# A change to a kernel

A Trainium2 kernel in Tile for eight cores. Each change is traced through the code before it is run; then its result is given, and at the end why.

## The inputs

From the reference program:

~~~python
kernel_name = 'mk_decoder_preln_d1_seqx_r2_d578eb'
~~~

The reference program's inputs, by name, type and shape, before any split over the cores:

~~~text
x: bfloat16 [8, 512, 512]
ctx_1024: bfloat16 [8, 512, 512]
L0_attn_W_attn: bfloat16 [512, 1536]
L0_attn_b_attn: bfloat16 [1536]
L0_attn_W_proj: bfloat16 [512, 512]
L0_attn_b_proj: bfloat16 [512]
L0_attn_q_gamma: bfloat16 [32]
L0_attn_q_beta: bfloat16 [32]
L0_attn_k_gamma: bfloat16 [32]
L0_attn_k_beta: bfloat16 [32]
L0_xattn_Wq: bfloat16 [512, 512]
L0_xattn_bq: bfloat16 [512]
L0_xattn_Wk: bfloat16 [512, 512]
L0_xattn_bk: bfloat16 [512]
L0_xattn_Wv: bfloat16 [512, 512]
L0_xattn_bv: bfloat16 [512]
L0_xattn_Wo: bfloat16 [512, 512]
L0_xattn_bo: bfloat16 [512]
L0_ffn_w_gate: bfloat16 [2048, 512]
L0_ffn_w_up: bfloat16 [2048, 512]
L0_ffn_w_down: bfloat16 [512, 2048]
~~~

## The kernel

This version passes the check below. Lines that stand in the diff are not repeated here, as marked.

~~~python
# ... lines 1 to 3 stand in the diff
DT = mybir.dt
F32, BF16, FP16 = DT.float32, DT.bfloat16, DT.float16
ALU = mybir.AluOpType
AF = mybir.ActivationFunctionType
AX = mybir.AxisListType
MESH = ("core_a", "core_b", "hbm")
# ... lines 10 to 91 stand in the diff
        V.tensor_copy(gbf[:], gb[:])
        V.tensor_scalar(gbf[:, 0:2], gbf[:, 0:2], SCALE, None, ALU.mult)
        bqs = cp.tile([P, 4], F32, name="bqs")
        V.tensor_scalar(bqs[:], colf[:, 8:12], SCALE, None, ALU.mult)
        def ln_stats(src):
            st = sp.tile([P, 6], F32, name="st")
            V.bn_stats(st[:], src)
            mv = sp.tile([P, 2], F32, name="mv")
            V.bn_aggr(mv[:], st[:])
            rs = sp.tile([P, 2], F32, name="rs")
            V.tensor_scalar(rs[:, 0:1], mv[:, 1:2], EPS, None, ALU.add)
# ... lines 103 to 114 stand in the diff
            h = wp.tile([P, D], BF16, name="h")
            S.activation(h[:], x_sb[:, t], AF.Identity, bias=rs[:, 1:2], scale=rs[:, 0:1])
# ... lines 117 to 295 stand in the diff
            V.tensor_scalar(qb[:], q16[:], -1536.0, None, ALU.add)
            qbT = fp.tile([P, NC, P], BF16, name="qbT")
            transpose_tile(qbT[:], qb[:], NC)
# ... lines 299 to 312 stand in the diff
            V.tensor_scalar(am2[:, 0:1], am2[:, 0:1], 1e-5, 1.0 / 127, ALU.max, ALU.mult)
            V.reciprocal(am2[:, 1:2], am2[:, 0:1])
            V.tensor_tensor(am2[:, 2:3], wscale[:, 2:3], am2[:, 0:1], ALU.mult)
            g16 = fp.tile([P, INNER], FP16, name="g16")
            V.tensor_scalar(g16[:], gu[:], am2[:, 1:2], 1536.0, ALU.mult, ALU.add)
            gq = fp.tile([P, INNER], BF16, name="gq")
# ... lines 319 to 331 stand in the diff
~~~

## The check

Each version is built for the chip and then run in the instruction-level simulator with its race detector on. The run must end, and the outputs must be finite and agree with the reference within bounds. A version can fail by a data race, a semaphore race, a deadlock, NaN or inf, wrong values, a read of memory that it has not written, or a refusal by the build. The simulator fills memory that was never written with NaN and refuses most reads of bytes that still belong to an earlier tile. Tile gives a tile its slot at its first write; tiles of one tag take their slots in the order in which the code first writes them, while other ready work may be reordered; a deadlock over slots is found when the kernel is built.

## Change 1, to the kernel above

~~~diff
--- before.py
+++ after.py
@@ -1,3 +1,4 @@
+import contextlib
 import concourse.bass as bass
 import concourse.tile as tile
 from concourse import mybir
@@ -10,82 +11,102 @@
 P, T, D, H, HD, INNER = 128, 512, 512, 16, 32, 2048
 NT = T // P
 NC = D // P
+UH = 8
+NU = NT * H // UH
+NCH = 8
 EPS = 1e-5
 NEG = -1e30
 CAUSAL = -1e9
 SCALE = HD ** -0.5
+GROUPS = [list(range(8))]
 def input_shard_spec():
-    return {"x": (MESH, None, None), "ctx_1024": (MESH, None, None)}
+    return {
+        "x": (MESH, None, None),
+        "ctx_1024": (MESH, None, None),
+        "L0_ffn_w_gate": (MESH, None),
+        "L0_ffn_w_up": (MESH, None),
+        "L0_ffn_w_down": (None, MESH),
+    }
 def kernel(tc, ins, outs):
     nc = tc.nc
     out = outs[0]
-    x_in, ctx_in = ins["x"], ins["ctx_1024"]
     V, S, G, PE = nc.vector, nc.scalar, nc.gpsimd, nc.tensor
-    import contextlib
     with contextlib.ExitStack() as es:
         cp = es.enter_context(tc.sbuf_pool(name="const", bufs=1))
         wp = es.enter_context(tc.sbuf_pool(name="work", bufs=2))
         sp = es.enter_context(tc.sbuf_pool(name="small", bufs=4))
-        ps_s = es.enter_context(tc.psum_pool(name="ps_s", bufs=2))
-        ps_t = es.enter_context(tc.psum_pool(name="ps_t", bufs=2))
-        ps_m = es.enter_context(tc.psum_pool(name="ps_m", bufs=2))
+        ps_a = es.enter_context(tc.psum_pool(name="ps_a", bufs=2))
+        ps_b = es.enter_context(tc.psum_pool(name="ps_b", bufs=2))
+        ps_d = es.enter_context(tc.psum_pool(name="ps_d", bufs=2))
+        ps_o = es.enter_context(tc.psum_pool(name="ps_o", bufs=1))
+        ps_m = es.enter_context(tc.psum_pool(name="ps_m", bufs=1))
         pro_stack = contextlib.ExitStack()
         pro = pro_stack.enter_context(tc.sbuf_pool(name="pro", bufs=1))
+        wide = [False]
+        turn = [0]
+        def pm(shape, dtype=F32):
+            if not wide[0]:
+                return ps_m.tile(shape, dtype, name="m")
+            turn[0] += 1
+            pool, nm = ((ps_a, "a"), (ps_b, "b"), (ps_a, "a"), (ps_b, "b"), (ps_m, "m"))[turn[0] % 5]
+            return pool.tile(shape, dtype, name=nm)
         x_sb = cp.tile([P, NT, D], BF16, name="x_sb")
-        nc.sync.dma_start(out=x_sb[:], in_=x_in[0].rearrange("(t p) d -> p t d", p=P))
+        xr = ins["x"][0].rearrange("(t p) d -> p t d", p=P)
+        nc.sync.dma_start(out=x_sb[:, 0:2], in_=xr[:, 0:2])
+        nc.sync.dma_start(out=x_sb[:, 2:4], in_=xr[:, 2:4])
         wattn = pro.tile([P, NC, 3 * D], BF16, name="wattn")
-        nc.scalar.dma_start(out=wattn[:], in_=ins["L0_attn_W_attn"][:, :].rearrange("(c p) o -> p c o", p=P))
-        wproj = cp.tile([P, NC, D], BF16, name="wproj")
-        nc.scalar.dma_start(out=wproj[:], in_=ins["L0_attn_W_proj"][:, :].rearrange("(c p) o -> p c o", p=P))
+        war = ins["L0_attn_W_attn"][:, :].rearrange("(c p) o -> p c o", p=P)
+        for c in range(NC):
+            nc.scalar.dma_start(out=wattn[:, c], in_=war[:, c])
         ctxT = pro.tile([P, NC, T], BF16, name="ctxT")
-        nc.sync.dma_start_transpose(out=ctxT[:], in_=ctx_in[0])
+        nc.sync.dma_start_transpose(out=ctxT[:], in_=ins["ctx_1024"][0])
         wT = {}
         for n in ("Wk", "Wv", "Wq", "Wo"):
             wT[n] = (pro if n in ("Wk", "Wv") else cp).tile([P, NC, D], BF16, name="wT" + n)
             nc.sync.dma_start_transpose(out=wT[n][:], in_=ins["L0_xattn_" + n][:, :])
-        wgT = cp.tile([P, NC, INNER], BF16, name="wgT")
-        wuT = cp.tile([P, NC, INNER], BF16, name="wuT")
-        wdT = cp.tile([P, INNER // P, D], BF16, name="wdT")
-        nc.sync.dma_start_transpose(out=wgT[:], in_=ins["L0_ffn_w_gate"][:, :])
-        nc.sync.dma_start_transpose(out=wuT[:], in_=ins["L0_ffn_w_up"][:, :])
-        nc.sync.dma_start_transpose(out=wdT[:], in_=ins["L0_ffn_w_down"][:, :])
+        wl = pro.tile([P, 3, 1024], BF16, name="wl")
+        nc.sync.dma_start_transpose(out=wl[:, 0].rearrange("p (c o) -> p c o", c=NC), in_=ins["L0_ffn_w_gate"][:, :])
+        nc.sync.dma_start_transpose(out=wl[:, 1].rearrange("p (c o) -> p c o", c=NC), in_=ins["L0_ffn_w_up"][:, :])
+        nc.sync.dma_start_transpose(out=wl[:, 2].rearrange("p (c o) -> p c o", c=2), in_=ins["L0_ffn_w_down"][:, :])
         rows = {}
-        for n, w in (("L0_attn_b_attn", D), ("L0_attn_b_proj", D), ("L0_xattn_bv", D), ("L0_xattn_bo", D)):
-            rows[n] = cp.tile([1, w], BF16, name="row" + n)
-            nc.scalar.dma_start(out=rows[n][:], in_=ins[n][ins[n].shape[0] - w:].unsqueeze(0))
         colb = cp.tile([P, 16], BF16, name="colb")
+        gb = cp.tile([P, 4], BF16, name="gb")
         with nc.allow_non_contiguous_dma(reason="bias columns"):
-            nc.scalar.dma_start(out=colb[:, 0:8], in_=ins["L0_attn_b_attn"][0:2 * D].rearrange("(c p) -> p c", p=P))
-            nc.scalar.dma_start(out=colb[:, 8:12], in_=ins["L0_xattn_bq"][:].rearrange("(c p) -> p c", p=P))
-            nc.scalar.dma_start(out=colb[:, 12:16], in_=ins["L0_xattn_bk"][:].rearrange("(c p) -> p c", p=P))
-            gb = cp.tile([P, 4], BF16, name="gb")
+            nc.gpsimd.dma_start(out=colb[:, 0:8], in_=ins["L0_attn_b_attn"][0:2 * D].rearrange("(c p) -> p c", p=P))
             for j, n in enumerate(("q_gamma", "q_beta", "k_gamma", "k_beta")):
                 for r in range(4):
                     nc.gpsimd.dma_start(out=gb[r * HD:(r + 1) * HD, j:j + 1], in_=ins["L0_attn_" + n][:].unsqueeze(1))
-        ident = cp.tile([P, P], BF16, name="ident")
-        G.memset(ident[:], 0.0)
+            nc.gpsimd.dma_start(out=colb[:, 8:12], in_=ins["L0_xattn_bq"][:].rearrange("(c p) -> p c", p=P))
+            nc.gpsimd.dma_start(out=colb[:, 12:16], in_=ins["L0_xattn_bk"][:].rearrange("(c p) -> p c", p=P))
+        for n in ("L0_attn_b_attn", "L0_attn_b_proj", "L0_xattn_bv", "L0_xattn_bo"):
+            rows[n] = cp.tile([1, D], BF16, name="row" + n)
+            nc.scalar.dma_start(out=rows[n][:], in_=ins[n][ins[n].shape[0] - D:].unsqueeze(0))
+        wproj = cp.tile([P, NC, D], BF16, name="wproj")
+        nc.scalar.dma_start(out=wproj[:], in_=ins["L0_attn_W_proj"][:, :].rearrange("(c p) o -> p c o", p=P))
+        def const(shape, dtype, name, value):
+            t = cp.tile(shape, dtype, name=name)
+            V.memset(t[:], value)
+            return t
+        neghalf = const([P, 1], F32, "neghalf", -0.5)
+        eps_col = const([P, 1], F32, "eps_col", EPS)
+        ident = const([P, P], BF16, "ident", 0.0)
         G.affine_select(out=ident[:], in_=ident[:], compare_op=ALU.not_equal, fill=1.0, base=0, pattern=[[-1, P]], channel_multiplier=1)
-        cmask = cp.tile([P, P], BF16, name="cmask")
-        G.memset(cmask[:], 0.0)
+        cmask = const([P, P], BF16, "cmask", 0.0)
         G.affine_select(out=cmask[:], in_=cmask[:], compare_op=ALU.is_ge, fill=CAUSAL, base=0, pattern=[[-1, P]], channel_multiplier=1)
-        ones_row = cp.tile([1, P], BF16, name="ones_row")
-        G.memset(ones_row[:], 1.0)
-        ones_bf = cp.tile([P, P], BF16, name="ones_bf")
-        G.memset(ones_bf[:], 1.0)
-        ones_f = cp.tile([P, P], F32, name="ones_f")
-        G.memset(ones_f[:], 1.0)
-        neghalf = cp.tile([P, 1], F32, name="neghalf")
-        G.memset(neghalf[:], -0.5)
-        hmask = cp.tile([P, 4], F32, name="hmask")
-        G.memset(hmask[:], 1.0)
+        ones_row = const([1, P], BF16, "ones_row", 1.0)
+        ones_bf = const([P, P], BF16, "ones_bf", 1.0)
+        ones_f = const([P, P], F32, "ones_f", 1.0)
+        hmask = const([P, 4], F32, "hmask", 1.0)
         G.affine_select(out=hmask[:], in_=hmask[:], compare_op=ALU.is_ge, fill=0.0, base=0, pattern=[[-HD, 4]], channel_multiplier=1)
         G.affine_select(out=hmask[:], in_=hmask[:], compare_op=ALU.is_ge, fill=0.0, base=HD - 1, pattern=[[HD, 4]], channel_multiplier=-1)
-        blk = cp.tile([P, P], BF16, name="blk")
-        V.memset(blk[:], 1.0 / HD)
+        blk = const([P, P], BF16, "blk", 1.0 / HD)
         V.tensor_tensor(blk[:].rearrange("p (a b) -> p a b", a=4), blk[:].rearrange("p (a b) -> p a b", a=4),
                         hmask[:].unsqueeze(2).to_broadcast([P, 4, HD]), ALU.mult)
         cen = cp.tile([P, P], BF16, name="cen")
         V.tensor_tensor(cen[:], ident[:], blk[:], ALU.subtract)
+        tgt = cp.tile([P, UH, 8], F32, name="tgt")
+        for j in range(8):
+            V.memset(tgt[:, :, j:j + 1], float(2 * (31 - j) - T))
         colf = cp.tile([P, 16], F32, name="colf")
         V.tensor_copy(colf[:], colb[:])
         gbf = cp.tile([P, 4], F32, name="gbf")
@@ -103,12 +124,13 @@
             G.tensor_tensor(rs[:, 0:1], rs[:, 0:1], neghalf[:], ALU.pow)
             V.tensor_scalar(rs[:, 1:2], mv[:, 0:1], rs[:, 0:1], -1.0, ALU.mult, ALU.mult)
             return rs
-        def transpose_tile(dst, src, n):
+        def transpose_tile(dst, src, n, copy=None):
             for a in range(0, n, 4):
-                pt = ps_m.tile([P, 4, P], BF16, name="m")
+                pt = pm([P, 4, P], BF16)
                 for c in range(4):
                     PE.transpose(pt[:, c], src[:, (a + c) * P:(a + c + 1) * P], ident[:])
-                S.copy(dst[:, a:a + 4], pt[:])
+                (copy or S.copy)(dst[:, a:a + 4], pt[:])
+        wide[0] = True
         hT = pro.tile([P, NC, T], BF16, name="hT")
         for t in range(NT):
             rs = ln_stats(x_sb[:, t])
@@ -117,179 +139,221 @@
             transpose_tile(hT[:, :, t * P:(t + 1) * P], h[:], NC)
         qT = cp.tile([P, 4, T], BF16, name="qT")
         kpad = cp.tile([P, H, T], BF16, name="kpad")
-        for b in range(8):
-            pq = ps_m.tile([P, T], F32, name="m")
+        for b in (0, 4, 1, 5, 2, 6, 3, 7):
+            pq = pm([P, T])
             for c in range(NC):
                 PE.matmul(pq[:], wattn[:, c, b * P:(b + 1) * P], hT[:, c], start=c == 0, stop=c == NC - 1)
             raw = pro.tile([P, T], BF16, name="qraw", bufs=2)
-            S.activation(raw[:], pq[:], AF.Identity, bias=colf[:, b:b + 1])
-            pc = ps_s.tile([P, T], F32, name="s")
+            V.tensor_scalar(raw[:], pq[:], colf[:, b:b + 1], None, ALU.add)
+            pc = ps_d.tile([P, T], F32, name="d")
             PE.matmul(pc[:], cen[:], raw[:], start=True, stop=True)
-            qc = pro.tile([P, T], BF16, name="qc", bufs=2)
-            S.copy(qc[:], pc[:])
             sq = pro.tile([P, T], BF16, name="sq", bufs=2)
-            V.tensor_tensor(sq[:], qc[:], qc[:], ALU.mult)
-            pv = ps_m.tile([P, T], F32, name="m")
+            S.activation(sq[:], pc[:], AF.Square)
+            pv = pm([P, T])
             PE.matmul(pv[:], blk[:], sq[:], start=True, stop=True)
-            ve = pro.tile([P, T], F32, name="ve", bufs=2)
-            V.tensor_scalar(ve[:], pv[:], EPS, None, ALU.add)
-            S.activation(ve[:], ve[:], AF.Ln)
-            rst = pro.tile([P, T], BF16, name="rst", bufs=2)
-            S.activation(rst[:], ve[:], AF.Exp, scale=-0.5)
-            V.tensor_tensor(rst[:], qc[:], rst[:], ALU.mult)
+            lnv = pro.tile([P, T], F32, name="lnv", bufs=2)
+            S.activation(lnv[:], pv[:], AF.Ln, bias=eps_col[:])
+            S.activation(lnv[:], lnv[:], AF.Exp, scale=-0.5)
             j = 0 if b < 4 else 2
+            qn = pro.tile([P, T], BF16, name="qn", bufs=2)
+            V.scalar_tensor_tensor(qn[:], pc[:], gbf[:, j:j + 1], lnv[:], ALU.mult, ALU.mult)
             if b < 4:
-                V.tensor_scalar(qT[:, b], rst[:], gbf[:, j:j + 1], gbf[:, j + 1:j + 2], ALU.mult, ALU.add)
+                V.tensor_scalar(qT[:, b], qn[:], gbf[:, j + 1:j + 2], None, ALU.add)
             else:
-                kt = pro.tile([P, T], BF16, name="kt", bufs=2)
-                V.tensor_scalar(kt[:], rst[:], gbf[:, j:j + 1], gbf[:, j + 1:j + 2], ALU.mult, ALU.add)
+                V.tensor_scalar(qn[:], qn[:], gbf[:, j + 1:j + 2], None, ALU.add)
                 for r in range(4):
-                    G.tensor_scalar(kpad[:, (b - 4) * 4 + r], kt[:], hmask[:, r:r + 1], 1.0, ALU.mult, ALU.mult)
+                    G.tensor_scalar(kpad[:, (b - 4) * 4 + r], qn[:], hmask[:, r:r + 1], 1.0, ALU.mult, ALU.mult)
         vaug = cp.tile([P, NT, H, HD + 1], BF16, name="vaug")
         G.memset(vaug[:, :, :, HD:HD + 1], 1.0)
         for t in range(NT):
-            pv = ps_m.tile([P, D], F32, name="m")
+            pv = pm([P, D])
             for c in range(NC):
                 PE.matmul(pv[:], hT[:, c, t * P:(t + 1) * P], wattn[:, c, 2 * D:], start=c == 0, stop=False)
             PE.matmul(pv[:], ones_row[:], rows["L0_attn_b_attn"][:], start=False, stop=True)
-            S.copy(vaug[:, t, :, 0:HD], pv[:].rearrange("p (h d) -> p h d", h=H))
+            V.tensor_copy(vaug[:, t, :, 0:HD], pv[:].rearrange("p (h d) -> p h d", h=H))
         xkpad = cp.tile([P, H, T], BF16, name="xkpad")
         for b in range(4):
-            pk = ps_m.tile([P, T], F32, name="m")
+            pk = pm([P, T])
             for c in range(NC):
                 PE.matmul(pk[:], wT["Wk"][:, c, b * P:(b + 1) * P], ctxT[:, c], start=c == 0, stop=c == NC - 1)
-            kt = pro.tile([P, T], BF16, name="kt", bufs=2)
+            kt = pro.tile([P, T], BF16, name="qn", bufs=2)
             S.activation(kt[:], pk[:], AF.Identity, bias=colf[:, 12 + b:13 + b])
             for r in range(4):
                 G.tensor_scalar(xkpad[:, b * 4 + r], kt[:], hmask[:, r:r + 1], 1.0, ALU.mult, ALU.mult)
         xvaug = cp.tile([P, NT, H, HD + 1], BF16, name="xvaug")
         G.memset(xvaug[:, :, :, HD:HD + 1], 1.0)
         for t in range(NT):
-            pv = ps_m.tile([P, D], F32, name="m")
+            pv = pm([P, D])
             for c in range(NC):
                 PE.matmul(pv[:], ctxT[:, c, t * P:(t + 1) * P], wT["Wv"][:, c], start=c == 0, stop=False)
             PE.matmul(pv[:], ones_row[:], rows["L0_xattn_bv"][:], start=False, stop=True)
-            S.copy(xvaug[:, t, :, 0:HD], pv[:].rearrange("p (h d) -> p h d", h=H))
+            V.tensor_copy(xvaug[:, t, :, 0:HD], pv[:].rearrange("p (h d) -> p h d", h=H))
+        wscale = cp.tile([P, 8], F32, name="wscale")
+        wall = cp.tile([P, 8, 3, 1024], BF16, name="wall")
+        parts = cp.tile([P, 4], F32, name="wparts")
+        V.memset(parts[:], 0.0)
+        for wi in range(3):
+            junk = pro.tile([P, 1024], BF16, name="junk")
+            S.activation(junk[:], wl[:, wi], AF.Abs, accum_out=parts[:, wi:wi + 1])
+        allp = cp.tile([P, 8, 4], F32, name="allp")
+        with tc.collective(replica_groups=GROUPS, shared_outs=[allp[:]], sems=1) as cc:
+            cc.remote_dma_broadcast_einops(allp[:], parts[:], remote_sem=cc.sems[0], repeat="R p f -> S p R f")
+            cc.wait_inc(cc.sems[0], 16, acquire=[allp[:]])
+        tot = cp.tile([P, 4], F32, name="wtot")
+        V.tensor_reduce(tot[:], allp[:].rearrange("p r f -> p f r"), AX.X, ALU.add)
+        pt = pm([P, 4])
+        PE.matmul(pt[:, 0:3], ones_f[:], tot[:, 0:3], start=True, stop=True)
+        V.tensor_scalar(wscale[:, 0:3], pt[:, 0:3], 1.0 / (D * INNER), 1e-5, ALU.mult, ALU.max)
+        V.reciprocal(wscale[:, 3:6], wscale[:, 0:3])
+        wt = wl
+        for wi in range(3):
+            G.tensor_scalar(wt[:, wi], wl[:, wi], wscale[:, 3 + wi:4 + wi], 192.0, ALU.mult, ALU.add)
+            G.tensor_scalar(wt[:, wi], wt[:, wi], 193.0, 191.0, ALU.min, ALU.max)
+            G.tensor_scalar(wt[:, wi], wt[:, wi], -192.0, 1.0, ALU.add, ALU.mult)
+        with tc.collective(replica_groups=GROUPS, shared_outs=[wall[:]], sems=1) as cc:
+            cc.remote_dma_broadcast_einops(wall[:].rearrange("p r a b -> p r (a b)"), wt[:].rearrange("p a b -> p (a b)"),
+                                           remote_sem=cc.sems[0], repeat="R p f -> S p R f")
+            cc.wait_inc(cc.sems[0], 16, acquire=[wall[:]])
+        wide[0] = False
         pro_stack.close()
         fp = es.enter_context(tc.sbuf_pool(name="ffn", bufs=1))
-        wq = {}
-        wscale = cp.tile([P, 8], F32, name="wscale")
-        def prep_ffn_weights():
-            parts = cp.tile([P, 12], F32, name="wparts")
-            flat = {}
-            for wi, w in enumerate((wgT, wuT, wdT)):
-                flat[wi] = w[:].rearrange("p a b -> p (a b)")
-                for k in range(4):
-                    junk = fp.tile([P, INNER], BF16, name="junk")
-                    S.activation(junk[:], flat[wi][:, k * INNER:(k + 1) * INNER], AF.Abs, accum_out=parts[:, wi * 4 + k:wi * 4 + k + 1])
-            tot = cp.tile([P, 3], F32, name="wtot")
-            V.tensor_reduce(tot[:], parts[:].rearrange("p (a b) -> p a b", a=3), AX.X, ALU.add)
-            pt = ps_m.tile([P, 4], F32, name="m")
-            PE.matmul(pt[:, 0:3], ones_f[:], tot[:], start=True, stop=True)
-            V.tensor_scalar(wscale[:, 0:3], pt[:, 0:3], 1.0 / (D * INNER), 1e-5, ALU.mult, ALU.max)
-            V.reciprocal(wscale[:, 3:6], wscale[:, 0:3])
-            for wi, n in enumerate("gud"):
-                wq[n] = (wgT, wuT, wdT)[wi]
-                for k in range(4):
-                    for hh in range(2):
-                        sl = slice(k * INNER + hh * 1024, k * INNER + hh * 1024 + 1024)
-                        o = flat[wi][:, sl]
-                        a = fp.tile([P, 1024], BF16, name="wqa", bufs=2)
-                        G.tensor_scalar(a[:], flat[wi][:, sl], wscale[:, 3 + wi:4 + wi], 192.0, ALU.mult, ALU.add)
-                        G.tensor_scalar(a[:], a[:], 193.0, 191.0, ALU.min, ALU.max)
-                        G.tensor_scalar(o, a[:], -192.0, 1.0, ALU.add, ALU.mult)
-        def attend(i, qTs, kp, va, nk, mask_of, heads_per=2):
-            o_ps = [ps_m.tile([P, 8, HD + 1], F32, name="m") for _ in range(2)]
-            for h0 in range(0, H, heads_per):
-                st = ps_t.tile([P, heads_per, 4, P], F32, name="st")
-                for hh in range(heads_per):
-                    h = h0 + hh
-                    diag, extra = mask_of(h)
-                    for j in range(nk):
-                        o = st[:, hh, j]
-                        PE.matmul(o, kp[:, h, j * P:(j + 1) * P], qTs(h // 4), start=True, stop=False)
-                        ex = extra(j)
-                        PE.matmul(o, ones_bf[:], diag, start=False, stop=ex is None)
-                        if ex is not None:
-                            PE.matmul(o, ex, ident[:], start=False, stop=True)
-                pT = wp.tile([P, heads_per, 4, P], BF16, name="pT")
-                S.activation(pT[:, :, 0:nk], st[:, :, 0:nk], AF.Exp)
-                for hh in range(heads_per):
-                    h = h0 + hh
-                    for j in range(nk):
-                        PE.matmul(o_ps[h // 8][:, h % 8], pT[:, hh, j], va[:, j, h], start=j == 0, stop=j == nk - 1)
-            o = wp.tile([P, H, HD], BF16, name="o")
-            for g in range(2):
-                rec = sp.tile([P, 8, 1], F32, name="rec")
-                V.reciprocal(rec[:], o_ps[g][:, :, HD:HD + 1])
-                V.tensor_tensor(o[:, g * 8:(g + 1) * 8], o_ps[g][:, :, 0:HD], rec[:].to_broadcast([P, 8, HD]), ALU.mult)
+        gath = fp.tile([P, 2, 8, D], BF16, name="gath")
+        outr = out.rearrange("r (t p) d -> t p r d", p=P)
+        x1s, xqs, x2s, osb = {}, {}, {}, {}
+        def normalize(o, o_ps):
+            rec = sp.tile([P, 8, 1], F32, name="rec")
+            V.reciprocal(rec[:], o_ps[:, :, HD:HD + 1])
+            V.tensor_tensor(o, o_ps[:, :, 0:HD], rec[:].to_broadcast([P, 8, HD]), ALU.mult)
+        def project(o, w, brow):
             oT = wp.tile([P, NC, P], BF16, name="oT")
             transpose_tile(oT[:], o[:].rearrange("p h d -> p (h d)"), NC)
-            return oT
-        def project(oT, w, brow):
-            pp = ps_m.tile([P, D], F32, name="m")
+            pp = pm([P, D])
             for c in range(NC):
                 PE.matmul(pp[:], oT[:, c], w[:, c], start=c == 0, stop=False)
             PE.matmul(pp[:], ones_row[:], brow[:], start=False, stop=True)
             return pp
-        gath = cp.tile([P, 2, 8, D], BF16, name="gath")
-        outr = out.rearrange("r (t p) d -> t p r d", p=P)
-        for i in range(NT):
+        def phase_self(i):
             nk = i + 1
             mx = sp.tile([P, H], F32, name="mx")
-            def self_mask(h, i=i, nk=nk, mx=mx):
-                s = ps_s.tile([P, T], F32, name="s")
-                PE.matmul(s[:, 0:nk * P], qT[:, h // 4, i * P:(i + 1) * P], kpad[:, h, 0:nk * P], start=True, stop=False)
+            o = wp.tile([P, H, HD], BF16, name="o")
+            for h in range(H):
+                if h % 8 == 0:
+                    o_ps = ps_o.tile([P, 8, HD + 1], F32, name="o_ps")
+                s = ps_a.tile([P, T], F32, name="a")
+                PE.matmul(s[:, 0:nk * P], qT[:, h // 4, i * P:nk * P], kpad[:, h, 0:nk * P], start=True, stop=False)
                 PE.matmul(s[:, i * P:nk * P], ident[:], cmask[:], start=False, stop=True)
                 V.tensor_reduce(mx[:, h:h + 1], s[:, 0:nk * P], AX.X, ALU.max)
                 dg = wp.tile([P, P], BF16, name="dg", bufs=4)
                 G.tensor_scalar(dg[:], ident[:], mx[:, h:h + 1], -1.0, ALU.mult, ALU.mult)
-                return dg[:], (lambda j: cmask[:] if j == i else None)
-            oT = attend(i, lambda b: qT[:, b, i * P:(i + 1) * P], kpad, vaug, nk, self_mask)
-            pp = project(oT, wproj, rows["L0_attn_b_proj"])
-            x1 = wp.tile([P, D], F32, name="x1")
+                st = ps_d.tile([P, 4, P], F32, name="d")
+                for j in range(nk):
+                    PE.matmul(st[:, j], kpad[:, h, j * P:(j + 1) * P], qT[:, h // 4, i * P:nk * P], start=True, stop=False)
+                    PE.matmul(st[:, j], ones_bf[:], dg[:], start=False, stop=j != i)
+                    if j == i:
+                        PE.matmul(st[:, j], cmask[:], ident[:], start=False, stop=True)
+                pT = wp.tile([P, 4, P], BF16, name="pT", bufs=2)
+                S.activation(pT[:, 0:nk], st[:, 0:nk], AF.Exp)
+                for j in range(nk):
+                    PE.matmul(o_ps[:, h % 8], pT[:, j], vaug[:, j, h], start=j == 0, stop=j == nk - 1)
+                if h % 8 == 7:
+                    normalize(o[:, h - 7:h + 1], o_ps)
+            pp = project(o, wproj, rows["L0_attn_b_proj"])
+            x1 = wp.tile([P, D], F32, name="x1", bufs=4)
             V.tensor_tensor(x1[:], pp[:], x_sb[:, i], ALU.add)
             rs = ln_stats(x1[:])
             h2 = wp.tile([P, D], BF16, name="h")
-            S.activation(h2[:], x1[:], AF.Identity, bias=rs[:, 1:2], scale=rs[:, 0:1])
+            G.tensor_scalar(h2[:], x1[:], rs[:, 0:1], rs[:, 1:2], ALU.mult, ALU.add)
             h2T = wp.tile([P, NC, P], BF16, name="h2T")
             transpose_tile(h2T[:], h2[:], NC)
-            xq = wp.tile([P, 4, P], BF16, name="xq")
-            pq = ps_m.tile([P, 4, P], F32, name="m")
+            xq = wp.tile([P, 4, P], BF16, name="xq", bufs=3)
+            pq = pm([P, 4, P])
             for b in range(4):
                 for c in range(NC):
                     PE.matmul(pq[:, b], wT["Wq"][:, c, b * P:(b + 1) * P], h2T[:, c], start=c == 0, stop=c == NC - 1)
             for b in range(4):
                 S.activation(xq[:, b], pq[:, b], AF.Identity, bias=bqs[:, b:b + 1], scale=SCALE)
-            def top_mask(h, xq=xq):
-                s = ps_s.tile([P, T], F32, name="s")
-                PE.matmul(s[:], xq[:, h // 4], xkpad[:, h], start=True, stop=True)
-                y = wp.tile([P, T], F32, name="y")
-                t8 = sp.tile([P, 4, 8], F32, name="t8")
-                src = s
-                for r in range(4):
-                    V.max(t8[:, r], src[:])
-                    V.match_replace(y[:], t8[:, r], src[:], NEG)
-                    src = y
-                pen = wp.tile([P, T], BF16, name="pen")
-                V.tensor_scalar(pen[:], y[:], NEG / 2, NEG, ALU.is_gt, ALU.mult)
-                dg = wp.tile([P, P], BF16, name="dg", bufs=4)
-                G.tensor_scalar(dg[:], ident[:], t8[:, 0, 0:1], -1.0, ALU.mult, ALU.mult)
-                return dg[:], (lambda j: pen[:, j * P:(j + 1) * P])
-            oT = attend(i, lambda b: xq[:, b], xkpad, xvaug, NT, top_mask)
-            pp = project(oT, wT["Wo"], rows["L0_xattn_bo"])
-            x2 = wp.tile([P, D], F32, name="x2")
-            V.tensor_tensor(x2[:], pp[:], x1[:], ALU.add)
-            if i == 0:
-                prep_ffn_weights()
+            x1s[i], xqs[i] = x1, xq
+        piv, mneg, cnts, y8s, thr, ops = {}, {}, {}, {}, {}, {}
+        cands = {}
+        def scores(pool, nm, u, k):
+            h = (u % 2) * UH + k
+            s = pool.tile([P, T], F32, name=nm)
+            PE.matmul(s[:], xqs[u // 2][:, h // 4], xkpad[:, h], start=True, stop=True)
+            return s
+        def cand(u, k):
+            if k == 0:
+                cands[u] = wp.tile([P, UH, NCH, 8], F32, name="cands")
+            s = scores(ps_a, "a", u, k)
+            for c in range(NCH):
+                V.max(cands[u][:, k, c], s[:, c * (T // NCH):(c + 1) * (T // NCH)])
+        def pivot(u):
+            t24 = wp.tile([P, UH, 3, 8], F32, name="t24")
+            for k in range(UH):
+                src = cands[u][:, k].rearrange("p c e -> p (c e)")
+                for r in range(3):
+                    V.max(t24[:, k, r], src)
+                    if r < 2:
+                        V.match_replace(src, t24[:, k, r], src, NEG)
+            piv[u] = sp.tile([P, UH], F32, name="piv")
+            mneg[u] = sp.tile([P, UH], F32, name="mneg")
+            hi = sp.tile([P, UH], F32, name="hi")
+            u24 = t24[:, :, 2, 7]
+            V.tensor_scalar(hi[:], u24, -1.0 - 2.0 ** -20, None, ALU.mult)
+            V.scalar_tensor_tensor(piv[u][:], u24, -1.0 + 2.0 ** -20, hi[:], ALU.mult, ALU.max)
+            V.tensor_scalar(mneg[u][:], t24[:, :, 0, 0], -1.0, None, ALU.mult)
+            cnts[u] = sp.tile([P, UH], F32, name="cnt")
+            y8s[u] = wp.tile([P, UH, 8], F32, name="y8")
+        def below(u, k):
+            h = (u % 2) * UH + k
+            s = ps_b.tile([P, T], F32, name="b")
+            PE.matmul(s[:], xqs[u // 2][:, h // 4], xkpad[:, h], start=True, stop=False, skip_group_check=True)
+            sg = wp.tile([P, T], BF16, name="sgn", bufs=4)
+            S.activation(sg[:], s[:], AF.Sign, bias=piv[u][:, k:k + 1], accum_out=cnts[u][:, k:k + 1])
+            pen = wp.tile([P, T], BF16, name="pen", bufs=4)
+            G.tensor_scalar(pen[:], sg[:], 1.0, NEG, ALU.add, ALU.mult)
+            PE.matmul(s[:], ident[:], pen[:], start=False, stop=True, skip_group_check=True)
+            V.max(y8s[u][:, k], s[:])
+        def threshold(u):
+            oh = wp.tile([P, UH, 8], F32, name="oh")
+            V.tensor_tensor(oh[:], cnts[u][:].unsqueeze(2).to_broadcast([P, UH, 8]), tgt[:], ALU.is_equal)
+            V.tensor_tensor(oh[:], oh[:], y8s[u][:], ALU.mult)
+            thr[u] = sp.tile([P, UH], F32, name="thr")
+            V.tensor_reduce(thr[u][:], oh[:], AX.X, ALU.add)
+        def attend(u, k):
+            h = (u % 2) * UH + k
+            i = u // 2
+            if k == 0:
+                ops[u] = ps_o.tile([P, UH, HD + 1], F32, name="o_ps")
+                if i not in osb:
+                    osb[i] = wp.tile([P, H, HD], BF16, name="ox")
+            s = scores(ps_b, "b", u, k)
+            lack = wp.tile([P, T], BF16, name="sgn", bufs=4)
+            S.activation(lack[:], s[:], AF.Relu, bias=thr[u][:, k:k + 1], scale=-1.0)
+            pen = wp.tile([P, T], BF16, name="pen", bufs=4)
+            G.tensor_scalar(pen[:], lack[:], NEG, mneg[u][:, k:k + 1], ALU.mult, ALU.add)
+            st = ps_d.tile([P, 4, P], F32, name="d")
+            for j in range(4):
+                PE.matmul(st[:, j], xkpad[:, h, j * P:(j + 1) * P], xqs[i][:, h // 4], start=True, stop=False)
+                PE.matmul(st[:, j], pen[:, j * P:(j + 1) * P], ident[:], start=False, stop=True)
+            pT = wp.tile([P, 4, P], BF16, name="pT", bufs=2)
+            S.activation(pT[:], st[:], AF.Exp)
+            for j in range(4):
+                PE.matmul(ops[u][:, k], pT[:, j], xvaug[:, j, h], start=j == 0, stop=j == 3)
+            if k == UH - 1:
+                normalize(osb[i][:, h - 7:h + 1], ops[u])
+        def phase_ffn(i):
+            pp = project(osb[i], wT["Wo"], rows["L0_xattn_bo"])
+            x2 = fp.tile([P, D], F32, name="x2")
+            V.tensor_tensor(x2[:], pp[:], x1s[i][:], ALU.add)
             rs = ln_stats(x2[:])
             h3 = fp.tile([P, D], F32, name="h3")
-            S.activation(h3[:], x2[:], AF.Identity, bias=rs[:, 1:2], scale=rs[:, 0:1])
+            G.tensor_scalar(h3[:], x2[:], rs[:, 0:1], rs[:, 1:2], ALU.mult, ALU.add)
             am = sp.tile([P, 4], F32, name="am")
             V.tensor_reduce(am[:, 0:1], h3[:], AX.X, ALU.max, apply_absolute_value=True)
             V.tensor_scalar(am[:, 0:1], am[:, 0:1], 1e-5, 1.0 / 127, ALU.max, ALU.mult)
             V.reciprocal(am[:, 1:2], am[:, 0:1])
-            V.tensor_scalar(am[:, 2:4], wscale[:, 0:2], am[:, 0:1], None, ALU.mult)
+            V.tensor_scalar(am[:, 2:3], wscale[:, 0:1], am[:, 0:1], 0.5, ALU.mult, ALU.mult)
+            V.tensor_scalar(am[:, 3:4], wscale[:, 1:2], am[:, 0:1], am[:, 2:3], ALU.mult, ALU.mult)
             q16 = fp.tile([P, D], FP16, name="q16")
             V.tensor_scalar(q16[:], h3[:], am[:, 1:2], 1536.0, ALU.mult, ALU.add)
             qb = fp.tile([P, D], BF16, name="qb")
@@ -299,14 +363,16 @@
             gu = fp.tile([P, INNER], F32, name="gu")
             for k in range(4):
                 sl = slice(k * 512, (k + 1) * 512)
-                pg = ps_m.tile([P, 512], F32, name="m")
+                pg = pm([P, 512])
                 for c in range(NC):
-                    PE.matmul(pg[:], qbT[:, c], wq["g"][:, c, sl], start=c == 0, stop=c == NC - 1)
+                    PE.matmul(pg[:], qbT[:, c], wall[:, 2 * k:2 * k + 2, 0, c * 256:(c + 1) * 256], start=c == 0, stop=c == NC - 1)
+                th = fp.tile([P, 512], F32, name="th", bufs=2)
+                S.activation(th[:], pg[:], AF.Tanh, scale=am[:, 2:3])
                 sg = fp.tile([P, 512], F32, name="sg", bufs=2)
-                S.activation(sg[:], pg[:], AF.Silu, scale=am[:, 2:3])
-                pu = ps_m.tile([P, 512], F32, name="m")
+                V.scalar_tensor_tensor(sg[:], th[:], 1.0, pg[:], ALU.add, ALU.mult)
+                pu = pm([P, 512])
                 for c in range(NC):
-                    PE.matmul(pu[:], qbT[:, c], wq["u"][:, c, sl], start=c == 0, stop=c == NC - 1)
+                    PE.matmul(pu[:], qbT[:, c], wall[:, 2 * k:2 * k + 2, 1, c * 256:(c + 1) * 256], start=c == 0, stop=c == NC - 1)
                 V.scalar_tensor_tensor(gu[:, sl], pu[:], am[:, 3:4], sg[:], ALU.mult, ALU.mult)
             am2 = sp.tile([P, 4], F32, name="am2")
             V.tensor_reduce(am2[:, 0:1], gu[:], AX.X, ALU.max, apply_absolute_value=True)
@@ -319,13 +385,31 @@
             V.tensor_scalar(gq[:], g16[:], -1536.0, None, ALU.add)
             gqT = fp.tile([P, 16, P], BF16, name="gqT")
             transpose_tile(gqT[:], gq[:], 16)
-            pd = ps_m.tile([P, D], F32, name="m")
+            pd = pm([P, D])
             for c in range(16):
-                PE.matmul(pd[:], gqT[:, c], wq["d"][:].rearrange("p a b -> p (a b)")[:, c * D:(c + 1) * D], start=c == 0, stop=c == 15)
+                PE.matmul(pd[:], gqT[:, c], wall[:, c // 2, 2, (c % 2) * 512:(c % 2) * 512 + 512], start=c == 0, stop=c == 15)
             x3 = wp.tile([P, D], BF16, name="x3")
             V.scalar_tensor_tensor(x3[:], pd[:], am2[:, 2:3], x2[:], ALU.mult, ALU.add)
-            with tc.collective(replica_groups=[list(range(8))], shared_outs=[gath[:, i % 2]], sems=1) as cc:
-                (recv,) = cc.sems
-                inc = cc.remote_dma_broadcast_einops(gath[:, i % 2], x3[:], remote_sem=recv, repeat="R p f -> S p R f")
-                cc.wait_inc(recv, 16, acquire=[gath[:, i % 2]])
+            with tc.collective(replica_groups=GROUPS, shared_outs=[gath[:, i % 2]], sems=1) as cc:
+                cc.remote_dma_broadcast_einops(gath[:, i % 2], x3[:], remote_sem=cc.sems[0], repeat="R p f -> S p R f")
+                cc.wait_inc(cc.sems[0], 16, acquire=[gath[:, i % 2]])
             nc.sync.dma_start(out=outr[i], in_=gath[:, i % 2])
+        phase_self(0)
+        for step in range(-1, NU + 1):
+            if step + 1 < NU and (step + 1) % 2 == 0 and (step + 1) // 2 + 1 < NT:
+                phase_self((step + 1) // 2 + 1)
+            for k in range(UH):
+                if 0 <= step < NU:
+                    below(step, k)
+                if step + 1 < NU:
+                    cand(step + 1, k)
+                if step - 1 >= 0:
+                    attend(step - 1, k)
+            if 0 <= step < NU:
+                threshold(step)
+            if step + 1 < NU:
+                pivot(step + 1)
+            if step - 1 >= 0 and (step - 1) % 2 == 1:
+                if step == NU:
+                    wide[0] = True
+                phase_ffn((step - 1) // 2)
~~~

### Trace

1. Inventory of the diff.
 - Head: `contextlib` import; constants UH=8, NU=8, NCH=8; FFN weights become sharded inputs.
 - Pools: PSUM `ps_a`, `ps_b`, `ps_d` (2 each), `ps_o`, `ps_m` (1 each); `pm` rotates over a/b/m when `wide[0]`.
 - Loads: `x_sb` in halves, `wattn` by chunk, `wl` [P,3,1024] from three transposes; `colb`, `gb`, `rows` reordered; constants through `V.memset`; new `eps_col`, `tgt`.
 - QKV: the norm reads `pc` from PSUM; `qn` replaces `kt`.
 - Weights: abs-sums into `parts`, broadcast to `allp`; quantised in place and broadcast to `wall`; `pro` closes and `fp` opens with `gath`.
 - Attention: `phase_self`, then a pipeline `cand`, `pivot`, `below`, `threshold`, `attend`.
 - FFN: Silu through Tanh, rhs from `wall`, `pm` tiles; new driver loop.

2. PSUM space. 2+2+2+1+1 = 8 tiles. The largest, [P,512] F32, is 2048 bytes; `o_ps` is 8*33*4 = 1056. Eight banks exist, so it fits exactly.

3. SBUF space after `fp` opens, in bytes per partition, small tiles padded to 32.
 - const: `x_sb`, Wq, Wo, `wproj`, `qT` at 4096 each = 20480; rows 4096; `kpad` and `xkpad` 32768; `vaug` and `xvaug` 8448; `wall` 49152; seven 256-byte tiles 1792; `ones_f` 512; the small ones about 512. Total 117760.
 - work, counted here: `h`, `oT`, `o`, `pT`, `ox`, `x3` 12288; `dg` 1024; `x1` 8192; `xq` 3072; `cands`, `sgn`, `pen` 12288; `t24` 1536; `y8` and `oh` 1024. Total of these 39424.
 - small: about 416*4 = 1664.
 - fp: `gath` 16384; `x2`, `h3` 4096; `q16`, `qb`, `qbT` 3072; `gu` 8192; `th`, `sg`, `g16`, `gq`, `gqT` 20480. Total 52224.
 The sum of the tiles counted is 211072. The Trainium skill's SBUF page leaves about 208 KiB = 212992, so 1920 remain. Before the close, `pro` holds about 47 KB, less than `fp`. It fits, tightly.

4. Shards. A gate shard is [256,512]; its transpose fills [P,4,256] = 1024 columns. A down shard [512,256] fills [P,2,512] = 1024. In `wall[:, 2 * k:2 * k + 2, 0, c * 256:(c + 1) * 256]`, k=0 takes ranks 0 and 1, INNER 0..511; k=3 takes ranks 6 and 7, up to 2047. The free size is 2*256 = 512, matching `pg`. For down, c=15 takes rank 7, second half: INNER 1920..2047. Rank order agrees with `outr`, whose r axis is filled from the same broadcast over the same mesh.

5. Scale collective. `V.memset(parts[:], 0.0)` covers column 3, and the three `accum_out` columns are 0..2, so all sixteen bytes sent are written. `allp` is [P,8,4], and "p r f -> p f r" summed over r gives [P,4]. The ones matmul sums partitions; the divisor D*INNER matches all eight shards together. The wait for 16 has the same form as the output broadcast, with eight senders.

6. Does `fp` overwrite `wl` while its broadcast still reads, or can a peer write `gath` onto live `pro` bytes? `wl` is an accessor of that send, so its release depends on it; `gath` is declared in `shared_outs`, so a peer's write is tied to the ready signal of this core, which follows the slot's release. No unordered access is visible.

7. Quantising in place: `wt = wl`, each Pool op reads and writes the same elements. Around 192 bf16 spacing is 1, so the add rounds to integers, the clamp gives 191..193, and -192 gives -1..1. All operands are SBUF.

8. Engine rules. The Pool inputs, `ident`, `sg`, `lack`, `x1`, `x2`, `wl`, `qn` among them, are all SBUF. Two-tensor Vector ops with PSUM, such as `pc` with `lnv`, `th` with `pg`, `pu` with `sg`: one PSUM input each, as the PSUM page demands.

9. Slots across steps. `xq` has 3 buffers: `phase_self(3)` runs at step 3, and the last reader of `xqs[0]` is `attend(1)` at step 2. `x1` has 4. `y8` is first written in `below(u,0)`; two slots suffice since `threshold(u)` ends the same step. `mneg[u]` is made at step u-1 and read at u+1, with 4 slots. `ox` for i is made at step 2i+1 and consumed by `phase_ffn(i)` at 2i+2.

10. Single-slot tags. `o_ps` in `phase_self` is normalised at h=7 before the next; `attend` finishes all eight heads within its step, and `phase_self` runs before that step's heads. `pm` with only `ps_m`: `pu` waits for `pg`, whose readers `th` and `sg` need nothing from `pu`. At step 8 `wide` turns on after the last attend. No cycle appears.

11. `below` reads a half-open group: `start=True, stop=False`, then Sign, then an accumulating ident matmul. Could another start clear its bits? Its bank is held by this tile only, and the other PE work uses other banks. The bits set by the first matmul remain, so the second adds; the Trainium skill's PSUM page allows a synchronised read of a partial sum. `skip_group_check=True` covers the group check on both.

12. Selection arithmetic. `piv` = max(-u24(1+2^-20), -u24(1-2^-20)) = -u24+|u24|*2^-20, so the 24th candidate and larger score +1. The count is 2*above-512; `tgt[j]` = 2*(31-j)-512, so above=24 picks j=7, rank 32; above=31 picks j=0, rank 32. If one chunk of 64 holds more than 8 of the top 24, above grows past 24, and up to 31 is covered. More would need strong clustering or ties. Removed entries become -2e30, finite; zeros in `oh` keep the sum finite.

13. `attend`: `lack` is 0 for s >= thr, so `pen` is `mneg`, constant along the row; softmax cancels its bf16 rounding. Otherwise lack*-1e30 drives exp to 0; even lack=100 stays at 1e32. `pen` as stationary with `ident` gives [key, query], matching `st`.

14. Silu: `am[2]` = 0.5*wg*am feeds Tanh; (tanh+1)*pg*pu*`am[3]`, where `am[3]` = wu*am*`am[2]`, equals silu(x)*up. The norm: Ln with `eps_col`, Exp at -0.5, gamma and then beta; correct.

15. `phase_self` groups: j groups run one after another in a bank, each finished before the next start; for j == i the third matmul closes. `o_ps` heads likewise.

16. Weighing. No fault was followed to an end. The riskiest accesses are the mid-group read in `below`, closed by its own bank and the `skip_group_check` flags, and the SBUF total, closed by 1920 spare bytes. Remaining doubt lies in that margin and in rare threshold rows. The forecast is a pass.

Verdict before the run: it passes the check (chance of passing: 77 in 100).

### Result

The version was refused by the build.

~~~text
ValueError: Not enough space for pool "ffn" with 51 kb per partition, max_allocated=0 in MemoryType.SB. There was 50.71875 kb per partition left
Pool allocated at kernel.py:244
~~~

## Trying a fix

The build counts 51 kb per partition for pool "ffn" against 50.71875 kb left: 52224 bytes against 51936, so 288 are missing. The pool's sum recounts to exactly 52224: `gath` 16384, `x2` and `h3` 4096, `q16`, `qb` and `qbT` 3072, `gu` 8192, `th` and `sg` 8192, `g16`, `gq` and `gqT` 12288. The other three open pools recount to 160896, with the 2048 bytes of `h2T` that step 3 left out, so the builder offers them and "ffn" 212832 bytes in all, 160 below the 212992 that the trace assumed; its margin of 1920 never existed. The change set this off with its new tiles, among them `wall` and the doubled `th`. A repair must free at least 288 bytes. One buffer of `th` is 2048, and its only reader is the next Vector op, so a single slot suffices without touching any value.

~~~diff
--- before.py
+++ after.py
@@ -367,5 +367,5 @@
                 for c in range(NC):
                     PE.matmul(pg[:], qbT[:, c], wall[:, 2 * k:2 * k + 2, 0, c * 256:(c + 1) * 256], start=c == 0, stop=c == NC - 1)
-                th = fp.tile([P, 512], F32, name="th", bufs=2)
+                th = fp.tile([P, 512], F32, name="th")
                 S.activation(th[:], pg[:], AF.Tanh, scale=am[:, 2:3])
                 sg = fp.tile([P, 512], F32, name="sg", bufs=2)
~~~

The pool shrinks to 50176 bytes, 49 kb, and 1760 of the 51936 stay free. With one slot the Tanh of the next `k` waits for the `sg` op of this one, which needs only `th`, `pg` and a slot of `sg` whose reader follows it, so no cycle arises. The values are unchanged. The refusal came before attention and FFN were built, so a fault there may have been hidden, for instance the two-rank `wall` operand or the selection pipeline. Chance of passing: 70 in 100.

The patched version passed the check.

The run confirms that freeing 2048 bytes in `ffn` is enough; the patched version was not run on a chip. The patch cures the fault and gives up at most the overlap of one `k`'s Tanh with the previous `sg` op. The sentence that the refusal came before attention and FFN were built is wrong: the 51 kb counts tiles that `phase_ffn` allocates, so that code had already been traced. What the refusal could still hide is a fault found after the pools are placed. "new tiles, among them `wall`" misleads: its 49152 bytes replace `wgT`, `wuT` and `wdT`, 49152 too. One buffer of `sg` would free the same 2048 bytes; that was not run.

## Why change 1 failed

The rule is the message's: a pool must fit whole into the space left when it is placed, and `pro_stack.close()` had already returned `pro`. What protected these lines before the change was a smaller total. Its printed tiles, `gath` in `const` included, sum to 204928, which is 7904 under the ceiling that the message implies; the change adds 8192. `work` alone grows by 9728, from 31744 to 41472, through tags such as `cands`, `sgn` and the deeper `x1`; the other pools together shrink by 1536.

On a chip. The build refuses this version, so no program exists and nothing reaches a chip.

The trace in hindsight. Step 3 went wrong: "about 208 KiB = 212992, so 1920 remain. … It fits, tightly." Its tile sums 117760, 1664 and 52224 recount the same, but 39424 leaves out `h2T`, two buffers of 1024: `work` is 41472 and the sum 213120. What it missed is `h2T`, whose 2048 bytes are more than the bytes counted as spare; the page says "≈208 KiB usable", and the real space was smaller than 212992 by only 160. The exact ceiling is not printed before the run. The printed code did show a total of 213120, above 212992, with `gath`, `th` and `sg` double-buffered in the last pool, so a refusal deserved far more weight than a pass at 77. Step 16 repeated the error by calling the total "closed by 1920 spare bytes" while naming that margin as a doubt.

The message does not speak of the questions that the other steps closed. The patched version keeps the lines they examined, apart from the one that allocates `th`, and passes the check.

To carry over. When a change adds or deepens many tiles and the pools sum to within about 2 KiB of 208 KiB, recount every tag against the code before closing the space question: one tag left out, like `h2T` here, can be larger than the margin.
